# A change to a kernel

A Trainium2 kernel in raw Bass. Each change is traced through the code before it is run; then its result is given, and at the end why.

## The inputs

From the reference program:

~~~python
kernel_name = 'mk_decoder_postln_d4_seqx_r4_43de13'
~~~

The reference program's inputs, by name, type and shape:

~~~text
x: float32 [2, 1024, 256]
ctx_1024: float32 [2, 154, 256]
mask_1xSxS2_ff0: float32 [1, 1024, 154]
L0_attn_Wq: float32 [256, 256]
L0_attn_Wk: float32 [256, 256]
L0_attn_Wv: float32 [256, 256]
L0_attn_Wb: float32 [256, 4]
L0_attn_conv_q: float32 [256, 1, 4]
L0_attn_conv_k: float32 [256, 1, 4]
L0_attn_conv_v: float32 [256, 1, 4]
L0_attn_g: float32 [64]
L0_attn_Wo: float32 [256, 256]
L0_xattn_Wq: float32 [256, 256]
L0_xattn_bq: float32 [256]
L0_xattn_Wk: float32 [256, 16]
L0_xattn_bk: float32 [16]
L0_xattn_Wv: float32 [256, 16]
L0_xattn_bv: float32 [16]
L0_xattn_Wo: float32 [256, 256]
L0_xattn_bo: float32 [256]
L0_ffn_index_b: int32 [512]
L0_ffn_index_t: int32 [512]
L0_ffn_sw1: float32 [128, 256]
L0_ffn_sb1: float32 [128]
L0_ffn_sw2: float32 [128, 256]
L0_ffn_sb2: float32 [128]
L0_ffn_sw3: float32 [256, 128]
L0_ffn_sb3: float32 [256]
L0_ffn_s_ln_g: float32 [128]
L0_ffn_s_ln_b: float32 [128]
L0_ffn_sg_w: float32 [1, 256]
L0_ffn_sg_b: float32 [1]
L0_ffn_eg_w: float32 [8, 256]
L0_ffn_eg_b: float32 [8]
L0_ffn_exp_bias: float32 [8]
L0_ffn_ew1: float32 [8, 128, 256]
L0_ffn_eb1: float32 [8, 128]
L0_ffn_ew2: float32 [8, 128, 256]
L0_ffn_eb2: float32 [8, 128]
L0_ffn_ew3: float32 [8, 256, 128]
L0_ffn_eb3: float32 [8, 256]
L0_ffn_sel_ln_g: float32 [128]
L0_ffn_sel_ln_b: float32 [128]
L1_attn_W_dq: float32 [256, 64]
L1_attn_W_uq: float32 [64, 256]
L1_attn_q_ln_g: float32 [64]
L1_attn_q_ln_b: float32 [64]
L1_attn_W_dkv: float32 [256, 64]
L1_attn_W_ukv: float32 [64, 512]
L1_attn_kv_ln_g: float32 [64]
L1_attn_kv_ln_b: float32 [64]
L1_attn_W_o: float32 [256, 256]
L1_xattn_kernel_q: float32 [1, 1, 256, 256]
L1_xattn_kernel_k: float32 [1, 1, 256, 256]
L1_xattn_kernel_v: float32 [1, 1, 256, 256]
L1_xattn_bias_q: float32 [256]
L1_xattn_bias_k: float32 [256]
L1_xattn_bias_v: float32 [256]
L1_ffn_w_gate: float32 [1024, 256]
L1_ffn_w_up: float32 [1024, 256]
L1_ffn_w_down: float32 [256, 1024]
L2_attn_W_qkv: float32 [768, 256]
L2_attn_W_out: float32 [256, 256]
L2_xattn_Wq: float32 [256, 256]
L2_xattn_bq: float32 [256]
L2_xattn_Wk: float32 [256, 256]
L2_xattn_bk: float32 [256]
L2_xattn_Wv: float32 [256, 256]
L2_xattn_bv: float32 [256]
L2_xattn_Wo: float32 [256, 256]
L2_xattn_bo: float32 [256]
L2_ffn_wqkv: float32 [2, 256, 1536]
L2_ffn_q_scale: float32 [2, 64]
L2_ffn_k_scale: float32 [2, 64]
L2_ffn_wo: float32 [2, 512, 256]
L2_ffn_ln_g: float32 [2, 256]
L2_ffn_ln_b: float32 [2, 256]
L2_ffn_w1: float32 [2, 256, 1364]
L2_ffn_b1: float32 [2, 1364]
L2_ffn_w2: float32 [2, 682, 256]
L2_ffn_b2: float32 [2, 256]
L3_attn_W_in: float32 [256, 1024]
L3_attn_conv_w: float32 [512, 1, 4]
L3_attn_conv_b: float32 [512]
L3_attn_W_out: float32 [512, 256]
L3_xattn_Wq: float32 [256, 256]
L3_xattn_bq: float32 [256]
L3_xattn_Wkv: float32 [256, 512]
L3_xattn_bkv: float32 [512]
L3_xattn_Wo: float32 [256, 256]
L3_xattn_bo: float32 [256]
L3_ffn_Wg: float32 [8, 256]
L3_ffn_W1: float32 [8, 256, 1024]
L3_ffn_b1: float32 [8, 1024]
L3_ffn_W2: float32 [8, 1024, 256]
L3_ffn_b2: float32 [8, 256]
~~~

## The kernel

This version passes the check below. Parts that the changes do not touch are left out, as marked.

~~~python
from contextlib import ExitStack, contextmanager
import numpy as np
import concourse.bass as bass
from concourse import mybir
F32 = mybir.dt.float32
BF16 = mybir.dt.bfloat16
I32 = mybir.dt.int32
U32 = mybir.dt.uint32
ALU = mybir.AluOpType
ACT = mybir.ActivationFunctionType
AX = mybir.AxisListType.X
P = 128
B = 2
S = 1024
D = 256
DC = D // P
TOK = B * S
NT = TOK // P
BLK = 512
# ... lines 20 to 34 left out
    sems = {n: nc.alloc_semaphore(f"{n}_{nc.next_id()}") for n in names}
# ... lines 36 to 38 left out
def sbuf(es, nc, name, shape, dt=F32):
    return es.enter_context(nc.sbuf_tensor(f"{name}_{nc.next_id()}", shape, dt))
# ... lines 41 to 51 left out
def setup(nc, K, w):
    with phase(nc, K.sems, "loaded ones_set masks_set") as (block, s):
        @block.sync
        def _(sp):
            sp.dma_start(K.XT[0][:], w["xT"]).then_inc(s["loaded"], 16)
            sp.dma_start(K.ctxT[:], w["ctxT"]).then_inc(s["loaded"], 16)
            sp.dma_start(K.Xtok[:], w["xtok"]).then_inc(s["loaded"], 16)
            sp.wait_ge(s["loaded"], 16 * 3)
        @block.gpsimd
        def _(pool):
# ... lines 62 to 67 left out
            ones = K.ones[:, 0:P]
# ... lines 69 to 84 left out
def finish(nc, K, wt, src, n_k, bias=None, relu=False):
# ... lines 86 to 146 left out
        def _(pool):
            for t in range(NT) if bias is not None else ():
                pool.tensor_tensor(K.Xtok[:, t, :], K.Xtok[:, t, :], bias, ALU.add).then_inc(s["biased"], 1)
# ... lines 150 to 169 left out
    K.cur = 1 - K.cur
def finish_features(nc, K, wt, src, n_k, bias, res):
    xo = K.XT[1 - K.cur]
    with ExitStack() as es, phase(nc, K.sems, "y_done sum_done turned stats_done std_done tok_done back_turned copied") as (block, s):
# ... lines 174 to 176 left out
        summed = lambda t: K.bank[2 + t % 4][:, 0:D]
        @block.tensor
        def _(pe):
# ... lines 180 to 185 left out
            def turn(p):
# ... lines 187 to 213 left out
        def _(dve):
            def add(j, h):
                dve.wait_ge(s["y_done"], DC * j + h + 1)
                y, old, out = K.bank[h][:], res[:, h, j * BLK:(j + 1) * BLK], rT[:, j % 2, h, :]
                dve.scalar_tensor_tensor(out=out, in0=y, scalar=bias[:, h:h + 1], in1=old, op0=ALU.add, op1=ALU.add).then_inc(s["sum_done"], 1)
# ... lines 219 to 226 left out
            def normalise(p):
# ... lines 228 to 231 left out
                for t in pair(p):
                    dve.tensor_scalar(K.Xtok[:, t, :], summed(t), st[:, t, 0:1], st[:, t, 8:9], ALU.subtract, ALU.mult).then_inc(s["tok_done"], 1)
# ... lines 234 to 245 left out
        def _(act):
            for p in range(NT // 2 + 1):
                if p < NT // 2:
                    act.wait_ge(s["stats_done"], p + 1)
                    act.activation(st[:, 2 * p:2 * p + 2, 8:9], st[:, 2 * p:2 * p + 2, 1:2], ACT.Sqrt, bias=K.eps[:, 0:1]).then_inc(s["std_done"], 1)
                for t in pair(p - 1) if p > 0 else ():
                    act.wait_ge(s["back_turned"], t + 1)
                    act.activation(xo[:, :, t * P:(t + 1) * P], K.bank[6 + t % 2][:, 0:D].rearrange("p (c k) -> p c k", c=2),
                                   ACT.Copy).then_inc(s["copied"], 1)
    K.cur = 1 - K.cur
def project(nc, K, es, n_m, n_k, wt, src, evac_act, evac_dve, n_blk=NB, loads=(), width=lambda j: BLK):
    with phase(nc, K.sems, "loaded done act_out dve_out") as (block, s):
        steps = [(m, j) for m in range(n_m) for j in range(n_blk)]
        @block.sync
        def _(sp):
            for dst, srcd in loads:
                sp.dma_start(dst, srcd).then_inc(s["loaded"], 16)
        @block.tensor
        def _(pe):
            pe.wait_ge(s["loaded"], 16 * len(loads)) if loads else None
# ... lines 266 to 272 left out
        def _(act):
            act.wait_ge(s["loaded"], 16 * len(loads)) if loads else None
# ... lines 275 to 279 left out
        def _(dve):
            dve.wait_ge(s["loaded"], 16 * len(loads)) if loads else None
# ... lines 282 to 285 left out
def load(nc, K, *pairs, later=()):
    K.late_count += 16 * len(later)
    with phase(nc, K.sems, "loaded") as (block, s):
        @block.sync
        def _(sp):
            for dst, src in pairs[0::2]:
                sp.dma_start(dst, src).then_inc(s["loaded"], 16)
            for dst, src in later:
                sp.dma_start(dst, src).then_inc(K.late, 16)
            if pairs:
                sp.wait_ge(s["loaded"], 16 * len(pairs))
        @block.scalar
        def _(act):
            for dst, src in pairs[1::2]:
                act.dma_start(dst, src).then_inc(s["loaded"], 16)
def arrive(nc, K):
    with nc.Block() as block:
        @block.sync
        def _(sp):
            sp.wait_ge(K.late, K.late_count)
def copy_to(dst, bias=None, relu=False):
    def by_act(act, m, j, src):
        if bias is None:
            return act.activation(dst(m, j), src, ACT.Copy)
        return act.activation(dst(m, j), src, ACT.Relu if relu else ACT.Identity, bias=bias(m))
    def by_dve(dve, m, j, src):
        if bias is None:
            return dve.tensor_copy(dst(m, j), src)
        if relu:
            return dve.tensor_scalar(dst(m, j), src, bias(m), 0.0, ALU.add, ALU.max)
        return dve.tensor_scalar(dst(m, j), src, bias(m), None, ALU.add)
# ... lines 317 to 321 left out
def ctx_values(nc, K, V, Wv, bias_row, relu, live=True):
    with phase(nc, K.sems, "done summed") as (block, s):
# ... lines 324 to 343 left out
                    dve.drain()
def L1_xattn_layout(i):
    maskT = np.ascontiguousarray(pad(np.asarray(i["mask_1xSxS2_ff0"])[0].T, 0, 2 * P))
    return {"L1x_Wq": rows(i["L1_xattn_kernel_q"][0, 0]), "L1x_Wk": rows(i["L1_xattn_kernel_k"][0, 0]),
# ... lines 348 to 353 stand in the diff
        bv = sbuf(es, nc, "bv", [P, D])
        maskT = sbuf(es, nc, "maskT", [P, 2, S])
        QT = sbuf(es, nc, "QT", [P, DC, TOK])
        KT = sbuf(es, nc, "KT", [P, DC, B * 256])
# ... lines 358 to 361 left out
        a, v = copy_to(lambda m, j: QT[:, m, j * BLK:(j + 1) * BLK], lambda m: bq[:, m:m + 1], True)
        project(nc, K, es, DC, DC, lambda k, m: Wq[:, k, m * P:(m + 1) * P], block_of(K.XT[K.cur]), a, v)
        arrive(nc, K)
        a, v = copy_to(lambda m, j: KT[:, m, :], lambda m: bk[:, m:m + 1], True)
        project(nc, K, es, DC, DC, lambda k, m: Wk[:, k, m * P:(m + 1) * P],
# ... lines 367 to 372 stand in the diff
                    j, kt = divmod(n, 2)
                    for k in range(DC):
                        last = pe.matmul(K.bank[n][:], KT[:, k, (j // 2) * 256 + kt * P:(j // 2) * 256 + (kt + 1) * P],
                                         QT[:, k, j * BLK:(j + 1) * BLK], start=(k == 0), stop=(k == DC - 1))
                    last.then_inc(s["done"], 1)
            @block.scalar
            def _(act):
                for n in range(2 * NB):
                    act.wait_ge(s["done"], n + 1)
                    j, kt = divmod(n, 2)
                    act.activation(ST[:, kt, j * BLK:(j + 1) * BLK], K.bank[n][:], ACT.Relu, scale=float(D) ** -0.5).then_inc(s["relued"], 1)
# ... lines 384 to 392 left out
HD = D // HEADS
# ... lines 394 to 405 left out
def cross_attention(nc, K, w, pre, scale, alibi=None):
    with ExitStack() as es:
# ... lines 408 to 410 left out
        with ExitStack() as inside:
# ... lines 412 to 416 left out
            with ExitStack() as temp:
# ... lines 418 to 431 left out
                with phase(nc, K.sems, "spread turned out") as (block, s):
                    VbT = Pr[:].rearrange("p (n hk) -> p n hk", hk=HK)
                    @block.vector
                    def _(dve):
                        dve.tensor_scalar(sign[:], K.head_rows[:], -scale, None, ALU.mult)
# ... lines 437 to 473 left out
            with phase(nc, K.sems, names) as (block, s):
# ... lines 475 to 477 left out
                sc = lambda n, g: K.bank[3 * (n % 2) + g]
# ... lines 479 to 481 left out
                def _(pool):
                    def bias(m):
# ... lines 484 to 497 left out
                def _(pe):
# ... lines 499 to 510 left out
                    def turn(n, g):
# ... lines 512 to 634 left out
        load(nc, K, later=((rel[:], w["L3x_rel"]), (slopes[:], spread(w["L3x_slopes"]))))
# ... lines 636 to 640 left out
def L2_xattn(nc, K, w):
    with ExitStack() as es:
# ... lines 643 to 658 left out
        scale = float(D) ** -0.5
# ... lines 660 to 664 left out
            def _(pool):
                pool.memset(PT[:, :, 1, :], 0.0).then_inc(s["zeroed"], 1)
# ... lines 667 to 774 left out
    K.cur = 1 - K.cur
TAPS = 4
# ... lines 777 to 781 left out
def L3_attn(nc, K, w):
    with ExitStack() as es:
        Wout = sbuf(es, nc, "Wout", [P, L3A_M, D])
        Y = sbuf(es, nc, "Y", [P, L3A_M, TOK])
        with ExitStack() as inside:
# ... lines 787 to 789 left out
            H = sbuf(inside, nc, "H", [P, L3A_M, B, TAPS - 1 + S])
# ... lines 791 to 794 left out
            with phase(nc, K.sems, "padded done gated h_done conv_done silu_gated silu_done") as (block, s):
# ... lines 796 to 821 left out
                def _(pool):
                    pool.memset(H[:, :, :, 0:TAPS - 1], 0.0).then_inc(s["padded"], 1)
                    for n, (m, j) in enumerate(steps):
                        pool.wait_ge(s["silu_gated"], n + 1)
                        pool.tensor_tensor(Y[:, m, j * BLK:(j + 1) * BLK], acc[:, n % 2, :], ss[:, n % 2, :], ALU.mult).then_inc(s["silu_done"], 1)
                @block.vector
                def _(dve):
                    def gate(n):
# ... lines 830 to 851 left out
EXPERTS = 8
INTER = 1024
# ... lines 854 to 856 left out
ROUND = 1.5 * 2.0 ** 23
# ... lines 858 to 866 left out
        def _(pool):
            pool.iota(ints[:], pattern=[[1, n]], base=0, channel_multiplier=0).then_inc(s["counted"], 1)
        @block.vector
        def _(dve):
            dve.wait_ge(s["counted"], 1)
            dve.tensor_copy(dst, ints[:])
# ... lines 873 to 927 left out
            def _(act):
                for k in range(len(groups)):
                    act.wait_ge(s["stats_done"], k + 1)
                    v = st[:, k * GT:(k + 1) * GT]
                    act.activation(v[:, :, 8:9], v[:, :, 1:2], ACT.Sqrt, bias=K.eps[:, 0:1]).then_inc(s["std_done"], 1)
# ... lines 933 to 939 left out
def route_tokens(nc, K, w, xT, x_rows, W1, W2, b1, weights_in, slot, ew, token_at, w_at):
    PAIRS = 2 * NT
    with ExitStack() as es:
        Wg = sbuf(es, nc, "Wg", [P, DC, EXPERTS])
# ... lines 944 to 964 left out
        with phase(nc, K.sems, names) as (block, s):
# ... lines 966 to 975 left out
            def _(pool):
                pool.iota(ints[:], pattern=[[1, P]], base=0, channel_multiplier=0).then_inc(s["counted"], 1)
                pool.iota(token_ints[:, 0], pattern=[[1, NT]], base=0, channel_multiplier=0).then_inc(s["counted"], 1)
                pool.iota(token_ints[:, 1], pattern=[[0, NT]], base=0, channel_multiplier=1).then_inc(s["counted"], 1)
# ... lines 980 to 1014 left out
            def _(dve):
                def step(f, *args):
                    f(*args)
                    dve.drain()
# ... lines 1019 to 1044 left out
                total = upto[:, 2]
# ... lines 1046 to 1052 left out
                T, end = tiles[:, 3], upto[:, a]
# ... lines 1054 to 1104 left out
def run_experts(nc, K, x_rows, y_rows, W1, W2, b1, weights_in, token_at, w_at):
    HALF = IC // 2
    TURNS = SLOT_TILES // 3
    with ExitStack() as es:
        Xg = sbuf(es, nc, "x_gathered", [P, 3, D])
        XgT = sbuf(es, nc, "x_gatheredT", [P, 3, DC, P])
        H = K.XT[0][:, 0, 0:INTER]
# ... lines 1112 to 1115 left out
        with phase(nc, K.sems, names) as (block, s):
# ... lines 1117 to 1126 left out
            def _(sp):
                for q in range(3):
                    sp.sem_inc(stored[q], 16)
# ... lines 1130 to 1136 left out
            def _(pe):
# ... lines 1138 to 1145 left out
                def up(i, q, part, at):
# ... lines 1147 to 1150 left out
                    ins.then_inc(s["h_done"], 1)
# ... lines 1152 to 1158 left out
                def down(i, q, at):
# ... lines 1160 to 1164 left out
                    ins.then_inc(s["down_done"], 1)
                def tile(i, q, ahead):
# ... lines 1167 to 1176 left out
                    down(i, q, expert(i, q))
                pe.sem_inc(s["turned"], 2)
                pe.sem_inc(s["down_done"], 1)
# ... lines 1180 to 1191 left out
            def _(dve):
                dve.sem_inc(s["x_out"], 1)
                dve.sem_inc(s["h_out"], 2)
                dve.sem_inc(s["y_out"], 3)
# ... lines 1196 to 1198 left out
                def h_out(i, q, part):
                    dve.wait_ge(s["turned"], i * 6 + 2 * q + part + 1)
                    dve.wait_ge(s["h_done"], i * 6 + 2 * q + part + 1)
                    dve.tensor_copy(H[:, part * BLK:(part + 1) * BLK], K.bank[part][:]).then_inc(s["h_out"], 1)
# ... lines 1203 to 1207 left out
                def tile(i, q, ahead):
# ... lines 1209 to 1212 left out
                    dve.wait_ge(s["down_done"], i * 3 + q + 2)
# ... lines 1214 to 1225 left out
            def _(act):
                act.sem_inc(s["gelu_done"], 2)
                with act.Fori(0, TURNS) as i:
                    for q in range(3):
                        for part in range(2):
                            act.wait_ge(s["down_done"], i * 3 + q + 1)
                            act.wait_ge(s["b_set"], i * 3 + q + 1)
                            act.wait_ge(s["turned"], i * 6 + 2 * q + part + 3)
                            for m in range(HALF):
                                c = part * HALF + m
                                ins = act.activation(HT[:, c, :], K.bank[2 + part][:, m * P:(m + 1) * P], ACT.Gelu, bias=bt[:, q, c:c + 1])
                            ins.then_inc(s["gelu_done"], 1)
INNER = 1024
QCLIP = 1e-5
# ... lines 1240 to 1278 stand in the diff
                    for t in range(NT):
                        pe.wait_ge(s["quantised"], t + 1)
                        if t >= 4:
                            pe.wait_ge(s["out"], t - 3)
# ... lines 1283 to 1290 stand in the diff
                    dve.tensor_reduce(big, K.Xtok[:], AX, ALU.max, apply_absolute_value=True)
                    dve.drain()
                    dve.tensor_scalar(big, big, QCLIP, None, ALU.max)
                    dve.drain()
                    dve.reciprocal(inv, big)
                    dve.tensor_scalar(unit, big, 1.0 / 127.0, None, ALU.mult)
# ... lines 1297 to 1302 stand in the diff
                        if t >= 1:
                            if t >= 3:
# ... lines 1305 to 1388 stand in the diff
                        act.activation(HqT[:, (t - 1) % 2].rearrange("p m k -> p (m k)"), K.bank[4][:].bitcast(BF16)[:, 0:INNER],
# ... lines 1390 to 1420 stand in the diff
def L2_attn(nc, K, w):
    xT = K.XT[K.cur]
    NQ = 2 * DC
    HALF = HPC // 2
    with ExitStack() as es:
        Wo = sbuf(es, nc, "Wo", [P, DC, D])
        OT = sbuf(es, nc, "OT", [P, DC, TOK])
        with ExitStack() as inside:
            W = sbuf(inside, nc, "Wqkv", [P, DC, 3 * D])
# ... lines 1430 to 1435 left out
            load(nc, K, (W[:], w["L2a_W"]), later=((Wo[:], w["L2a_Wo"]),))
            with ExitStack() as inn, phase(nc, K.sems, "done exp_done relu_done out same_set ones_zeroed") as (block, s):
# ... lines 1438 to 1441 left out
                def _(pe):
                    for n, (m, j) in enumerate(steps):
# ... lines 1444 to 1446 left out
                        for k in range(DC):
                            ins = pe.matmul(K.bank[n % 8][:], W[:, k, m * P:(m + 1) * P], xT[:, k, j * BLK:(j + 1) * BLK], start=(k == 0), stop=(k == DC - 1))
# ... lines 1449 to 1458 left out
                def _(dve):
# ... lines 1460 to 1463 left out
                    for n, (m, j) in enumerate(steps):
# ... lines 1465 to 1482 left out
            with phase(nc, K.sems, names) as (block, s):
# ... lines 1484 to 1542 left out
                def _(dve):
                    def output(n):
# ... lines 1545 to 1550 left out
                        dve.reciprocal(den[:], den[:]).then_inc(s["recip_done"], 1)
# ... lines 1552 to 1570 left out
    with phase(nc, K.sems, "step") as (block, s):
# ... lines 1572 to 1649 left out
        def _(pool):
            pool.memset(std[:], 0.0).then_inc(s["prepared"], 1)
            pool.memset(wide[:], 0.0).then_inc(s["prepared"], 1)
            pool.wait_ge(s["prepared"], 2)
            pool.tensor_copy(wide[:, n - 1:n], J[:, 0:1]).then_inc(s["prepared"], 1)
# ... lines 1655 to 1713 left out
    turned = np.roll(np.arange(D).reshape(DC, P), P // 2, axis=1).ravel()
# ... lines 1715 to 1725 left out
        def _(pool):
            for par in range(2):
                pool.memset(V[:, par].rearrange("p c t k -> p (c t k)"), 0.0).then_inc(s["zeroed"], 1)
        @block.tensor
        def _(pe):
            for t in range(NT):
                if t >= 8:
                    pe.wait_ge(s["act_out"] if t % 2 == 0 else s["dve_out"], (t - 8) // 2 + 1)
                pe.matmul(K.bank[t % 8][:, 0:D], cT[:, t * P:(t + 1) * P], ukv[:, D:2 * D], start=True, stop=True).then_inc(s["done"], 1)
# ... lines 1735 to 1748 left out
def L1_attn(nc, K, w):
# ... lines 1750 to 1752 left out
    with ExitStack() as es:
        Wo = sbuf(es, nc, "Wo", [P, DC, D])
        with ExitStack() as inside:
# ... lines 1756 to 1760 left out
            scale = float(HD) ** -0.5
# ... lines 1762 to 1774 left out
                with phase(nc, K.sems, "step") as (block, s):
                    @block.vector
                    def _(dve):
                        dve.tensor_scalar(masked[:], K.above[:], -1.0, None, ALU.mult)
                        dve.tensor_scalar(sign[:], K.head_rows[:], -scale, None, ALU.mult)
# ... lines 1780 to 1804 left out
            with phase(nc, K.sems, names) as (block, s):
                sc = lambda i: K.psum[:, 2 * (i % 2):2 * (i % 2) + 2, :].rearrange("p b k -> p (b k)")
# ... lines 1807 to 1827 left out
                def _(pe):
# ... lines 1829 to 1847 left out
                    def turn(i):
# ... lines 1849 to 1973 left out
        def _(act):
            for t in range(0, NT, 2):
                act.wait_ge(s["turned"], t + 1)
                act.activation(xo[:, :, t * P:(t + 1) * P], K.bank[t % 8][:, 0:D].rearrange("p (c k) -> p c k", c=2), ACT.Copy).then_inc(s["act_out"], 1)
        @block.vector
        def _(dve):
            for t in range(1, NT, 2):
                dve.wait_ge(s["turned"], t + 1)
                dve.tensor_copy(xo[:, :, t * P:(t + 1) * P], K.bank[t % 8][:, 0:D].rearrange("p (c k) -> p c k", c=2)).then_inc(s["dve_out"], 1)
def L0_ffn(nc, K, w):
# ... lines 1984 to 1987 left out
    with ExitStack() as es:
# ... lines 1989 to 1995 left out
        G = sbuf(es, nc, "gates", [P, PT4, L0E + 1])
        home = sbuf(es, nc, "home_row", [P, NT], U32)
        number_experts(nc, K, es, num[:], L0E)
        with ExitStack() as inn:
# ... lines 2000 to 2002 left out
            Wg = sbuf(inn, nc, "Wgate", [P, DC, L0E + 1])
# ... lines 2004 to 2069 left out
                def _(act):
                    for q in range(PT4):
                        act.wait_ge(s["turned"], q + 1)
                        act.activation(XmT[:, :, q * P:(q + 1) * P], K.bank[q][:, 0:D].rearrange("p (c k) -> p c k", c=2), ACT.Copy).then_inc(s["out"], 1)
# ... lines 2074 to 2096 left out
                def _(dve):
                    for n in range(NJ):
                        dve.wait_ge(s["silu_done"], n + 1)
                        dve.scalar_tensor_tensor(out=Z[:, n, :], in0=K.bank[2 * (n % 4) + 1][:], scalar=b2[:, expert(n):expert(n) + 1], in1=sl[:, n % 2, :],
                                                 op0=ALU.add, op1=ALU.mult).then_inc(s["z_done"], 1)
# ... lines 2102 to 2111 left out
                def _(pe):
                    for q in range(PT4):
                        for k in range(DC):
                            ins = pe.matmul(K.bank[0][:, q * 16:q * 16 + L0E + 1], XmT[:, k, q * P:(q + 1) * P], Wg[:, k, :], start=(k == 0), stop=(k == DC - 1))
                    ins.then_inc(s["scored"], 1)
# ... lines 2117 to 2144 left out
                def _(act):
                    act.wait_ge(s["biased"], 1)
                    act.activation(sc[:], sc[:], ACT.Sigmoid).then_inc(s["sigma_done"], 1)
                    act.wait_ge(s["ready"], 1)
                    act.activation(d[:, 1:3, :], d[:, 1:3, :], ACT.Sigmoid).then_inc(s["weights_done"], 1)
# ... lines 2150 to 2169 left out
            def _(act):
                act.wait_ge(s["turned"], 1)
                act.activation(gT[:], K.bank[0][0:L0E + 1, :], ACT.Copy).then_inc(s["turned_out"], 1)
                act.wait_ge(s["stats_done"], 1)
                act.activation(st[:, :, 8:9], st[:, :, 1:2], ACT.Sqrt, bias=K.eps[:, 0:1]).then_inc(s["std_done"], 1)
# ... lines 2175 to 2199 left out
            def _(sp):
                sp.wait_ge(s["added"], PT4 * (L0E + 1) + 1)
                sp.dma_start(pool_of_rows[TOK:TOK + PICKED].rearrange("(q p) d -> p q d", p=P), acc[:]).then_inc(s["stored"], 16)
                sp.wait_ge(s["stored"], 16)
# ... lines 2204 to 2206 left out
            def _(sp):
                sp.dma_start(pool_of_rows[0:TOK].rearrange("(t p) d -> p t d", p=P), K.Xtok[:]).then_inc(s["stored"], 16)
# ... lines 2209 to 2224 left out
def L0_attn(nc, K, w):
    xT = K.XT[K.cur]
    with ExitStack() as es:
# ... lines 2228 to 2230 left out
        with ExitStack() as q_life:
# ... lines 2232 to 2337 left out
                    def _(pe):
                        for t in range(NT):
                            for k in range(DC):
                                ins = pe.matmul(K.bank[0][:, t * L0H:(t + 1) * L0H], xT[:, k, t * P:(t + 1) * P], Wb[:, k, :], start=(k == 0), stop=(k == DC - 1))
                        ins.then_inc(s["done"], 1)
                    @block.scalar
                    def _(act):
                        act.wait_ge(s["done"], 1)
                        act.activation(beta[:], K.bank[0][:, 0:NT * L0H].rearrange("p (t h) -> p t h", h=L0H), ACT.Sigmoid)
# ... lines 2347 to 2383 left out
            with ExitStack() as inn:
# ... lines 2385 to 2387 left out
                M, MT, X = (sbuf(inn, nc, n, [P, 2, GT, P]) for n in ("M", "M_T", "X"))
# ... lines 2389 to 2485 left out
                    pool.tensor_copy(wide[:, NCH - 2:NCH], pick[:]).then_inc(s["step"], 1)
# ... lines 2487 to 2505 left out
                def _(act):
                    for t in range(NT):
                        act.wait_ge(s["wu_done"], t + 1)
                        act.activation(KV[:, t, :], K.bank[t % 2][:], ACT.Copy).then_inc(s["wu_out"], 1)
# ... lines 2510 to 2550 left out
                def _(pe):
                    pe.wait_ge(s["scanned"], 1)
                    for c in range(DC):
                        ins = pe.transpose(K.bank[0][0:NCH, c * P:(c + 1) * P], dC[:, c, :], K.ident[:])
                    ins.then_inc(s["turned"], 1)
            arrive(nc, K)
            with ExitStack() as inn, phase(nc, K.sems, "d_done o_done squared summed root scaled o_normed turned out") as (block, s):
                tmp = sbuf(inn, nc, "tmp", [P, 2, D])
# ... lines 2559 to 2599 left out
                        dve.tensor_tensor(v, v, inner(ms[:, t, :], D // L0H), ALU.mult).then_inc(s["scaled"], 1)
                @block.gpsimd
                def _(pool):
                    for t in range(NT):
                        pool.wait_ge(s["scaled"], t + 1)
                        pool.tensor_tensor(O[:, t, :], O[:, t, :], g4[:], ALU.mult).then_inc(s["o_normed"], 1)
# ... lines 2606 to 2619 left out
LH, LHD = 8, 64
LM = LH * LHD // P
# ... lines 2622 to 2625 left out
def xpos_tables():
    f = np.float32
    half = np.arange(0, LHD, 2, dtype=f)
    inv = f(1.0) / np.power(f(10000.0), half / f(LHD), dtype=f)
# ... lines 2630 to 2634 left out
    scale = np.power(base[None, :], power[:, None], dtype=f)
    scale = np.concatenate([scale, scale], axis=1)
# ... lines 2637 to 2656 left out
        def _(act):
            act.activation(sh[:, 0, 1:], v[:, 0], ACT.Copy)
        @block.vector
        def _(dve):
            dve.tensor_copy(sh[:, 1, 1:], v[:, 1])
def local_qkv(nc, K, tile_of, W, tab, QT, KT, V):
# ... lines 2663 to 2666 left out
    with ExitStack() as es, phase(nc, K.sems, "done squared ss_done root_done clamped r_ready crossed added normed turned t_out v_done v_out") as (block, s):
# ... lines 2668 to 2673 left out
        def _(pe):
# ... lines 2675 to 2686 left out
            def turn(n):
# ... lines 2688 to 2702 left out
        def _(act):
# ... lines 2704 to 2708 left out
            def turned_out(n):
# ... lines 2710 to 2751 left out
def local_attention(nc, K, b, QT, KT, V, window_mask, OT):
    NTB = S // P
    HALVES = LM // 2
    with ExitStack() as es, phase(nc, K.sems, "scored min_done exp_done recip_done normed turned pt_out_even pt_out_odd pv_done out") as (block, s):
# ... lines 2756 to 2765 left out
        def _(pe):
# ... lines 2767 to 2783 left out
            def turn(t, g):
# ... lines 2785 to 2865 left out
        def _(act):
            def exps(t, G):
# ... lines 2868 to 2871 left out
                for hh in range(2):
                    act.wait_ge(s["min_done"], 2 * (HALVES * t + G) + hh + 1)
                    for g in pairs_of(G):
                        h = 2 * g + hh
                        c0 = (g % 2) * 2 * P
                        act.activation(Pr[:, t % 2, h, ks], K.bank[2 * G + hh][:, c0 + ks.start:c0 + ks.stop], ACT.Exp, bias=stat[:, t % 2, 0, h:h + 1],
                                       scale=-1.0, accum_out=stat[:, t % 2, 1, h:h + 1]).then_inc(s["exp_done"], 1)
            def take_turned(n):
# ... lines 2880 to 2883 left out
                act.activation(dst, src, ACT.Copy).then_inc(s["pt_out_odd"], 1)
# ... lines 2885 to 2895 left out
        def _(pe):
            for n, (h, j) in enumerate(steps):
                for k in range(n_k):
                    ins = pe.matmul(K.bank[n][:], wt(k, h), src(k, j), start=(k == 0), stop=(k == n_k - 1))
                ins.then_inc(s["done"], 1)
# ... lines 2901 to 2909 left out
def L2_ffn(nc, K, w):
    x0, x1 = K.XT[K.cur], K.XT[1 - K.cur]
    with ExitStack() as es:
# ... lines 2913 to 2916 left out
        with phase(nc, K.sems, "step") as (block, s):
            @block.vector
            def _(dve):
                dve.tensor_scalar(J[:], J[:], 0.5, None, ALU.mult)
                for i, mask in enumerate((K.below, K.above, K.below, K.above)):
                    dve.tensor_scalar(wm[:, i * P:(i + 1) * P], mask[:], -1.0, None, ALU.mult)
                dve.memset(sh[:, :, 0:1], 0.0)
        h_of = lambda X: lambda k, j: X[:, 0, j * BLK:(j + 1) * BLK] if k == 0 else sh[:, j // 2, (j % 2) * BLK:(j % 2) * BLK + BLK]
        for l in range(L2D):
            X = x0 if l == 0 else x1
            pre = f"L2f{l}_"
            shift_half(nc, K, X, sh)
            with ExitStack() as att:
                OT = sbuf(att, nc, "OT", [P, LM, TOK])
                with ExitStack() as inn:
                    W = sbuf(inn, nc, "Wqkv", [P, DC, 3 * LM * P])
                    tab = sbuf(inn, nc, "tables", [P, 4, S // P, LHD])
                    sc = sbuf(inn, nc, "scales", [P, 4, LHD])
# ... lines 2935 to 2937 left out
                    with phase(nc, K.sems, "step") as (block, s):
                        @block.vector
                        def _(dve):
                            dve.tensor_scalar(sc[:, 0:2, :], sc[:, 0:2, :], -QK_SCALE, None, ALU.mult)
                            dve.drain()
                            for i in range(4):
                                dve.tensor_tensor(tab[:, i], tab[:, i], middle(sc[:, i, :], S // P), ALU.mult)
                    for b in range(B):
                        tile_of = lambda k, t: X[:, 0, b * S + t * P:b * S + (t + 1) * P] if k == 0 else sh[:, b, t * P:(t + 1) * P]
                        local_qkv(nc, K, tile_of, W, tab, QT, KT, V)
# ... lines 2948 to 2953 left out
            with ExitStack() as ff:
# ... lines 2955 to 2957 left out
                with ExitStack() as inn:
# ... lines 2959 to 2969 left out
                    with phase(nc, K.sems, "done gelu_done out") as (block, s):
                        @block.tensor
                        def _(pe):
                            for n, (m, j) in enumerate(steps):
# ... lines 2974 to 2981 left out
                        def _(act):
                            for n, (m, j) in enumerate(steps):
# ... lines 2984 to 2986 left out
                                act.activation(ge[:, n % 2, :], K.bank[2 * (n % 4) + 1][:], ACT.Gelu, bias=b1[:, HC + m:HC + m + 1]).then_inc(s["gelu_done"], 1)
                        @block.vector
                        def _(dve):
                            for n, (m, j) in enumerate(steps):
                                dve.wait_ge(s["gelu_done"], n + 1)
                                dve.scalar_tensor_tensor(out=GT[:, m, j * BLK:(j + 1) * BLK], in0=K.bank[2 * (n % 4)][:], scalar=b1[:, m:m + 1],
                                                         in1=ge[:, n % 2, :], op0=ALU.add, op1=ALU.mult).then_inc(s["out"], 1)
# ... lines 2994 to 2996 left out
                    with phase(nc, K.sems, "step") as (block, s):
                        @block.vector
                        def _(dve):
                            dve.tensor_tensor(x1[:, 0, :], x1[:, 0, :], x0[:, 0, :], ALU.add)
                        @block.gpsimd
                        def _(pool):
                            pool.tensor_tensor(x1[:, 1, :], x1[:, 1, :], x0[:, 1, :], ALU.add)
                    finish_features(nc, K, lambda k, h, j: W2[:, k, h * P:(h + 1) * P], block_of(GT), HIDP // P, b2, x1)
def program(nc, w, out, first=0, last=12):
    with ExitStack() as es:
        K = Fixed()
# ... lines 3008 to 3013 stand in the diff
        K.ones = sbuf(es, nc, "ones", [P, 8 * P])
        K.ident = sbuf(es, nc, "ident", [P, P])
        K.identb = sbuf(es, nc, "identb", [P, P], BF16)
        K.causal_T = sbuf(es, nc, "causal_T", [P, P])
        K.head_cols = sbuf(es, nc, "head_cols", [P, 8, P])
        K.head_rows = sbuf(es, nc, "head_rows", [P, 8])
        K.above = sbuf(es, nc, "above", [P, P], BF16)
        K.below = sbuf(es, nc, "below", [P, P], BF16)
        K.live_keys = sbuf(es, nc, "live_keys", [P, 1])
        K.eps = sbuf(es, nc, "eps", [P, 1])
        K.psum = es.enter_context(nc.psum_tensor("psum", [P, 8, BLK], F32))
        K.bank = [K.psum[:, i, :] for i in range(8)]
# ... lines 3026 to 3028 left out
        if last < len(SUBLAYERS):
            with nc.Block() as block:
                @block.sync
                def _(sp):
                    sp.dma_start(out.rearrange("b (t p) d -> p (b t) d", p=P), K.Xtok[:]).then_inc(K.stored, 16)
                    sp.wait_ge(K.stored, 16)
def layouts(i):
    x = np.asarray(i["x"]).reshape(TOK, D)
    out = {"xT": rows(x.T), "xtok": rows(x)}
    ctx = np.concatenate([pad(np.asarray(i["ctx_1024"])[b].T, 1, 2 * P) for b in range(B)], axis=1)
# ... lines 3039 to 3058 left out
~~~

## The check

Each version is built for the chip and then run in the instruction-level simulator with its race detector on. The run must end, and the outputs must be finite and agree with the reference within bounds. A version can fail by a data race, a semaphore race, a deadlock, NaN or inf, wrong values, a read of memory that it has not written, or a refusal by the build. The simulator fills memory that was never written with NaN and refuses most reads of bytes that still belong to an earlier tile.

## Change 1, to the kernel above

~~~diff
--- before.py
+++ after.py
@@ -348,6 +348,7 @@
             "L1x_Wv": rows(i["L1_xattn_kernel_v"][0, 0]), "L1x_bq": cols(i["L1_xattn_bias_q"]),
             "L1x_bk": cols(i["L1_xattn_bias_k"]), "L1x_bv": np.asarray(i["L1_xattn_bias_v"]), "L1x_maskT": rows(maskT)}
 def L1_xattn(nc, K, w):
+    hold_ffn_weights(nc, K)
     with ExitStack() as es:
         Wq, Wk, Wv = (sbuf(es, nc, n, [P, DC, D]) for n in ("Wq", "Wk", "Wv"))
         bq, bk = (sbuf(es, nc, n, [P, DC]) for n in ("bq", "bk"))
@@ -367,6 +368,9 @@
                 lambda k, j: K.ctxT[:, k].rearrange("p b n -> p (b n)"), a, v, n_blk=1)
         ctx_values(nc, K, V, Wv, bv[:], True)
         with phase(nc, K.sems, "done relued masked") as (block, s):
+            @block.sync
+            def _(sp):
+                issue_ffn_weights(sp, K, w)
             @block.tensor
             def _(pe):
                 for n in range(2 * NB):
@@ -1240,39 +1244,53 @@
 def L1_ffn_layout(i):
     return {"L1f_Wg": rows(np.asarray(i["L1_ffn_w_gate"]).T), "L1f_Wu": rows(np.asarray(i["L1_ffn_w_up"]).T),
             "L1f_Wd": rows(np.asarray(i["L1_ffn_w_down"]).T)}
+def hold_ffn_weights(nc, K):
+    K.held = ExitStack()
+    K.held_W = [sbuf(K.held, nc, f"W{n}", [P, INNER * D // P]) for n in "gud"]
+    K.late_count += 16 * 3
+def issue_ffn_weights(sp, K, w):
+    for i, n in enumerate(("L1f_Wg", "L1f_Wu", "L1f_Wd")):
+        sp.dma_start(K.held_W[i][:], w[n].rearrange("p c n -> p (c n)")).then_inc(K.late, 16)
 def L1_ffn(nc, K, w):
     xT = K.XT[K.cur]
     n_w = INNER * D
+    if K.held is None:
+        hold_ffn_weights(nc, K)
+        with nc.Block() as block:
+            @block.sync
+            def _(sp):
+                issue_ffn_weights(sp, K, w)
+    W = K.held_W
     with ExitStack() as es:
         r = sbuf(es, nc, "sum", [P, NT, D])
         Wq = [sbuf(es, nc, f"W{n}_int", [P, n_w // P], BF16) for n in "gud"]
         wsc = sbuf(es, nc, "w_scale", [P, 3, 3])
         xsc = sbuf(es, nc, "x_scale", [P, NT, 3])
         XqT = sbuf(es, nc, "XqT", [P, DC, TOK], BF16)
+        up_scale, up_down_scale, gate_scale, h_clip = (sbuf(es, nc, n, [P, NT]) for n in ("up_scale", "up_down_scale", "gate_scale", "h_clip"))
+        plus_round, minus_round = (sbuf(es, nc, n, [P, 1]) for n in ("plus_round", "minus_round"))
         with ExitStack() as inside:
-            W = [sbuf(inside, nc, f"W{n}", [P, n_w // P]) for n in "gud"]
             junk = sbuf(inside, nc, "junk", [P, n_w // P])
             tmp = sbuf(inside, nc, "x_scaled", [P, NT, D])
             xq = sbuf(inside, nc, "xq", [P, 2, D], BF16)
-            minus_round = sbuf(inside, nc, "minus_round", [P, 1])
-            with phase(nc, K.sems, "loaded summed total stepped constant quantised turned out") as (block, s):
-                @block.sync
-                def _(sp):
-                    for i, n in enumerate(("L1f_Wg", "L1f_Wu", "L1f_Wd")):
-                        sp.dma_start(W[i][:], w[n].rearrange("p c n -> p (c n)")).then_inc(s["loaded"], 16)
+            with phase(nc, K.sems, "summed total scale_done rounded clipped constant quantised turned out") as (block, s):
                 @block.scalar
                 def _(act):
-                    act.wait_ge(s["loaded"], 48)
+                    act.wait_ge(K.late, K.late_count)
                     for i in range(3):
                         act.activation(junk[:], W[i][:], ACT.Abs, accum_out=wsc[:, i, 0:1]).then_inc(s["summed"], 1)
                         act.drain()
+                    act.wait_ge(s["constant"], 2)
                     for t in range(NT):
                         act.wait_ge(s["turned"], t + 1)
                         act.activation(XqT[:, :, t * P:(t + 1) * P], K.bank[1 + t % 4][:].bitcast(BF16)[:, 0:D].rearrange("p (c k) -> p c k", c=2),
                                        ACT.Copy).then_inc(s["out"], 1)
-                    act.wait_ge(s["constant"], 1)
+                        if t in (4, 7, 10):
+                            i = (t - 4) // 3
+                            act.wait_ge(s["scale_done"], 1)
+                            act.activation(W[i][:], W[i][:], ACT.Identity, bias=plus_round[:, 0:1], scale=wsc[:, i, 2:3]).then_inc(s["rounded"], 1)
                     for i in range(3):
-                        act.wait_ge(s["stepped"], i + 1)
+                        act.wait_ge(s["clipped"], i + 1)
                         act.activation(Wq[i][:], W[i][:], ACT.Identity, bias=minus_round[:, 0:1])
                 @block.tensor
                 def _(pe):
@@ -1283,8 +1301,9 @@
                         for h in range(DC):
                             ins = pe.transpose(K.bank[1 + t % 4][:].bitcast(BF16)[:, h * P:(h + 1) * P], xq[:, t % 2, h * P:(h + 1) * P], K.identb[:])
                         ins.then_inc(s["turned"], 1)
-                    pe.wait_ge(s["summed"], 3)
-                    pe.matmul(K.bank[0][:, 0:3], K.ones[:, 0:P], wsc[:, :, 0], start=True, stop=True).then_inc(s["total"], 1)
+                        if t == 1:
+                            pe.wait_ge(s["summed"], 3)
+                            pe.matmul(K.bank[0][:, 0:3], K.ones[:, 0:P], wsc[:, :, 0], start=True, stop=True).then_inc(s["total"], 1)
                 @block.vector
                 def _(dve):
                     big, inv, unit = (xsc[:, :, i] for i in range(3))
@@ -1297,6 +1316,9 @@
                     dve.drain()
                     dve.tensor_scalar(inv, inv, 127.0, None, ALU.mult)
                     dve.drain()
+                    def clip(i):
+                        dve.wait_ge(s["rounded"], i + 1)
+                        dve.tensor_scalar(W[i][:], W[i][:], ROUND + 1.0, ROUND - 1.0, ALU.min, ALU.max).then_inc(s["clipped"], 1)
                     for t in range(NT + 1):
                         if t < NT:
                             dve.tensor_scalar(tmp[:, t, :], K.Xtok[:, t, :], xsc[:, t, 1:2], ROUND, ALU.mult, ALU.add)
@@ -1305,84 +1327,107 @@
                                 dve.wait_ge(s["turned"], t - 2)
                             dve.drain()
                             dve.tensor_scalar(xq[:, (t - 1) % 2, :], tmp[:, t - 1, :], ROUND, 127.0, ALU.subtract, ALU.min).then_inc(s["quantised"], 1)
-                    dve.wait_ge(s["total"], 1)
-                    dve.tensor_scalar(wsc[:, :, 1], K.bank[0][:, 0:3], 1.0 / n_w, QCLIP, ALU.mult, ALU.max)
+                        if t == 4:
+                            dve.wait_ge(s["total"], 1)
+                            dve.tensor_scalar(wsc[:, :, 1], K.bank[0][:, 0:3], 1.0 / n_w, QCLIP, ALU.mult, ALU.max)
+                            dve.drain()
+                            dve.reciprocal(wsc[:, :, 2], wsc[:, :, 1]).then_inc(s["scale_done"], 1)
+                        if t == 10:
+                            clip(0)
+                        if t == 13:
+                            clip(1)
+                    dve.tensor_scalar(gate_scale[:], xsc[:, :, 2], wsc[:, 0, 1:2], None, ALU.mult)
+                    dve.tensor_scalar(up_scale[:], xsc[:, :, 2], wsc[:, 1, 1:2], None, ALU.mult)
                     dve.drain()
-                    dve.reciprocal(wsc[:, :, 2], wsc[:, :, 1])
+                    dve.reciprocal(h_clip[:], up_scale[:])
+                    dve.tensor_scalar(up_down_scale[:], up_scale[:], wsc[:, 2, 1:2], None, ALU.mult)
                     dve.drain()
-                    for i in range(3):
-                        dve.tensor_scalar(W[i][:], W[i][:], wsc[:, i, 2:3], 1.0, ALU.mult, ALU.min)
-                        dve.drain()
-                        dve.tensor_scalar(W[i][:], W[i][:], -1.0, ROUND, ALU.max, ALU.add).then_inc(s["stepped"], 1)
+                    dve.tensor_scalar(h_clip[:], h_clip[:], QCLIP, None, ALU.mult)
+                    clip(2)
                 @block.gpsimd
                 def _(pool):
                     pool.memset(minus_round[:], -ROUND).then_inc(s["constant"], 1)
+                    pool.memset(plus_round[:], ROUND).then_inc(s["constant"], 1)
         Wg, Wu = (Wq[i][:].rearrange("p (c n) -> p c n", c=DC) for i in range(2))
         Wd = Wq[2][:].rearrange("p (c n) -> p c n", n=D)
-        def quantise(dve, src, tmp, out, sc):
-            dve.tensor_reduce(sc[:, 0:1], src, AX, ALU.max, apply_absolute_value=True)
-            dve.drain()
-            dve.tensor_scalar(sc[:, 0:1], sc[:, 0:1], QCLIP, None, ALU.max)
-            dve.drain()
-            dve.reciprocal(sc[:, 1:2], sc[:, 0:1])
-            dve.tensor_scalar(sc[:, 2:3], sc[:, 0:1], 1.0 / 127.0, None, ALU.mult)
-            dve.drain()
-            dve.tensor_scalar(sc[:, 1:2], sc[:, 1:2], 127.0, None, ALU.mult)
-            dve.drain()
-            dve.tensor_scalar(tmp, src, sc[:, 1:2], ROUND, ALU.mult, ALU.add)
-            dve.drain()
-            return dve.tensor_scalar(out, tmp, ROUND, 127.0, ALU.subtract, ALU.min)
         gate = lambda t, c: K.bank[6 * (t % 2) + c]
-        names = "scaled gate_done up_done silu_done h_done hq_done turned turned_out down_done sum_done"
+        both = lambda b: K.psum[:, b:b + 2, :].rearrange("p c n -> p (c n)")
+        names = "gate_done up_done silu_done h_done unit_done scale_done stepped hq_done turned turned_out down_done down_out"
         with phase(nc, K.sems, names) as (block, s):
-            hsc = sbuf(es, nc, "h_scale", [P, 2, 4])
+            big = sbuf(es, nc, "h_big", [P, 2])
+            unit, inv, out_scale = (sbuf(es, nc, n, [P, 4]) for n in ("h_unit", "h_inverse", "out_scale"))
             G = sbuf(es, nc, "gate", [P, 2, INNER])
-            H = sbuf(es, nc, "h", [P, INNER])
+            H = sbuf(es, nc, "h", [P, 2, INNER])
+            T = sbuf(es, nc, "h_scaled", [P, 2, INNER])
             Hq = sbuf(es, nc, "hq", [P, 2, INNER], BF16)
             HqT = sbuf(es, nc, "hqT", [P, 2, INNER // P, P], BF16)
-            wscale = sbuf(es, nc, "both_scales", [P, NT, 2])
             @block.tensor
             def _(pe):
-                def inner_product(t, part):
-                    if part == 0 and t >= 2:
+                def gate_product(t):
+                    if t >= 2:
                         pe.wait_ge(s["silu_done"], t - 1)
-                    if part == 1 and t >= 1:
+                    for c in range(2):
+                        for k in range(DC):
+                            ins = pe.matmul(gate(t, c)[:], XqT[:, k, t * P:(t + 1) * P], Wg[:, k, c * BLK:(c + 1) * BLK], start=(k == 0), stop=(k == DC - 1))
+                    ins.then_inc(s["gate_done"], 1)
+                def up_product(t):
+                    if t >= 1:
                         pe.wait_ge(s["h_done"], t)
                     for c in range(2):
                         for k in range(DC):
-                            ins = pe.matmul((gate(t, c), K.bank[2 + c])[part][:], XqT[:, k, t * P:(t + 1) * P], (Wg, Wu)[part][:, k, c * BLK:(c + 1) * BLK],
-                                            start=(k == 0), stop=(k == DC - 1))
-                    ins.then_inc((s["gate_done"], s["up_done"])[part], 1)
-                for part in range(2):
-                    inner_product(0, part)
-                for t in range(NT):
-                    if t + 1 < NT:
-                        for part in range(2):
-                            inner_product(t + 1, part)
+                            ins = pe.matmul(K.bank[2 + c][:], XqT[:, k, t * P:(t + 1) * P], Wu[:, k, c * BLK:(c + 1) * BLK], start=(k == 0), stop=(k == DC - 1))
+                    ins.then_inc(s["up_done"], 1)
+                def turn(t):
                     pe.wait_ge(s["hq_done"], t + 1)
                     if t >= 1:
                         pe.wait_ge(s["turned_out"], t)
                     for m in range(INNER // P):
                         ins = pe.transpose(K.bank[4][:].bitcast(BF16)[:, m * P:(m + 1) * P], Hq[:, t % 2, m * P:(m + 1) * P], K.identb[:])
                     ins.then_inc(s["turned"], 1)
+                def down(t):
                     pe.wait_ge(s["turned_out"], t + 1)
                     if t >= 1:
-                        pe.wait_ge(s["sum_done"], t)
+                        pe.wait_ge(s["down_out"], t)
                     for m in range(INNER // P):
                         ins = pe.matmul(K.bank[5][:, 0:D], HqT[:, t % 2, m, :], Wd[:, m, :], start=(m == 0), stop=(m == INNER // P - 1))
                     ins.then_inc(s["down_done"], 1)
+                gate_product(0)
+                up_product(0)
+                gate_product(1)
+                for t in range(NT + 1):
+                    if t + 1 < NT:
+                        up_product(t + 1)
+                    if t >= 1:
+                        turn(t - 1)
+                    if t + 2 < NT:
+                        gate_product(t + 2)
+                    if t >= 1:
+                        down(t - 1)
             @block.scalar
             def _(act):
-                act.wait_ge(s["scaled"], 1)
-                for t in range(NT + 1):
-                    if t < NT:
-                        act.wait_ge(s["gate_done"], t + 1)
-                        if t >= 2:
-                            act.wait_ge(s["h_done"], t - 1)
-                        for c in range(2):
-                            ins = act.activation(G[:, t % 2, c * BLK:(c + 1) * BLK], gate(t, c)[:], ACT.Silu, scale=wscale[:, t, 0:1])
-                        ins.then_inc(s["silu_done"], 1)
-                    if t > 0:
+                def silu(t):
+                    act.wait_ge(s["gate_done"], t + 1)
+                    if t >= 2:
+                        act.wait_ge(s["h_done"], t - 1)
+                    act.activation(G[:, t % 2, :], both(6 * (t % 2)), ACT.Silu, scale=gate_scale[:, t:t + 1]).then_inc(s["silu_done"], 1)
+                def step(t):
+                    act.wait_ge(s["scale_done"], t + 1)
+                    if t >= 2:
+                        act.wait_ge(s["hq_done"], t - 1)
+                    act.activation(T[:, t % 2, :], H[:, t % 2, :], ACT.Identity, bias=plus_round[:, 0:1], scale=inv[:, t % 4:t % 4 + 1]).then_inc(s["stepped"], 1)
+                def down_out(t):
+                    act.wait_ge(s["down_done"], t + 1)
+                    act.wait_ge(s["unit_done"], t + 1)
+                    act.activation(r[:, t, :], K.bank[5][:, 0:D], ACT.Copy, scale=out_scale[:, t % 4:t % 4 + 1]).then_inc(s["down_out"], 1)
+                silu(0)
+                for t in range(NT + 2):
+                    if 1 <= t <= NT:
+                        step(t - 1)
+                    if t >= 2:
+                        down_out(t - 2)
+                    if t + 1 < NT:
+                        silu(t + 1)
+                    if 1 <= t <= NT:
                         act.wait_ge(s["turned"], t)
                         if t >= 3:
                             act.wait_ge(s["down_done"], t - 2)
@@ -1390,31 +1435,42 @@
                                        ACT.Copy).then_inc(s["turned_out"], 1)
             @block.vector
             def _(dve):
-                for i in range(2):
-                    dve.tensor_scalar(wscale[:, :, i], xsc[:, :, 2], wsc[:, i, 1:2], None, ALU.mult)
-                dve.drain()
-                dve.sem_inc(s["scaled"], 1)
-                def total(t):
-                    dve.wait_ge(s["down_done"], t + 1)
-                    dve.scalar_tensor_tensor(out=r[:, t, :], in0=K.bank[5][:, 0:D], scalar=hsc[:, t % 2, 3:4], in1=K.Xtok[:, t, :],
-                                             op0=ALU.mult, op1=ALU.add).then_inc(s["sum_done"], 1)
+                def quantised(t):
+                    dve.wait_ge(s["stepped"], t + 1)
+                    if t >= 2:
+                        dve.wait_ge(s["turned"], t - 1)
+                    dve.tensor_scalar(Hq[:, t % 2, :], T[:, t % 2, :], ROUND, 127.0, ALU.subtract, ALU.min).then_inc(s["hq_done"], 1)
                 for t in range(NT):
                     dve.wait_ge(s["silu_done"], t + 1)
                     dve.wait_ge(s["up_done"], t + 1)
-                    for c in range(2):
-                        ins = dve.scalar_tensor_tensor(out=H[:, c * BLK:(c + 1) * BLK], in0=K.bank[2 + c][:], scalar=wscale[:, t, 1:2],
-                                                       in1=G[:, t % 2, c * BLK:(c + 1) * BLK], op0=ALU.mult, op1=ALU.mult)
-                    ins.then_inc(s["h_done"], 1)
+                    if t >= 2:
+                        dve.wait_ge(s["stepped"], t - 1)
+                    dve.tensor_tensor(H[:, t % 2, :], both(2), G[:, t % 2, :], ALU.mult).then_inc(s["h_done"], 1)
+                    if t >= 1:
+                        quantised(t - 1)
                     dve.drain()
-                    if t >= 2:
-                        dve.wait_ge(s["turned"], t - 1)
-                    quantise(dve, H[:], H[:], Hq[:, t % 2, :], hsc[:, t % 2, :]).then_inc(s["hq_done"], 1)
-                    dve.tensor_scalar(hsc[:, t % 2, 3:4], hsc[:, t % 2, 2:3], wsc[:, 2, 1:2], None, ALU.mult)
+                    dve.tensor_reduce(big[:, t % 2:t % 2 + 1], H[:, t % 2, :], AX, ALU.max, apply_absolute_value=True)
                     dve.drain()
-                    if t >= 1:
-                        total(t - 1)
-                total(NT - 1)
+                    if t >= 4:
+                        dve.wait_ge(s["unit_done"], t - 3)
+                    dve.tensor_scalar(unit[:, t % 4:t % 4 + 1], big[:, t % 2:t % 2 + 1], h_clip[:, t:t + 1], 1.0 / 127.0, ALU.max, ALU.mult)
+                    dve.drain()
+                    dve.reciprocal(inv[:, t % 4:t % 4 + 1], unit[:, t % 4:t % 4 + 1]).then_inc(s["scale_done"], 1)
+                quantised(NT - 1)
+            @block.gpsimd
+            def _(pool):
+                for t in range(NT + 3):
+                    if t < NT:
+                        pool.wait_ge(s["scale_done"], t + 1)
+                        if t >= 4:
+                            pool.wait_ge(s["down_out"], t - 3)
+                        pool.tensor_tensor(out_scale[:, t % 4:t % 4 + 1], unit[:, t % 4:t % 4 + 1], up_down_scale[:, t:t + 1], ALU.mult).then_inc(s["unit_done"], 1)
+                    if t >= 3:
+                        pool.wait_ge(s["down_out"], t - 2)
+                        pool.tensor_tensor(r[:, t - 3, :], r[:, t - 3, :], K.Xtok[:, t - 3, :], ALU.add)
         finish_tokens(nc, K, r)
+    K.held.close()
+    K.held = None
 def L2_attn_layout(i):
     W = np.asarray(i["L2_attn_W_qkv"]).T
     return {"L2a_W": rows(W), "L2a_Wo": rows(np.asarray(i["L2_attn_W_out"]).T)}
@@ -3008,6 +3064,7 @@
         K.sems, K.cur = [], 0
         K.out, K.stored = out, nc.alloc_semaphore("stored")
         K.late, K.late_count = nc.alloc_semaphore("late_weights"), 0
+        K.held = None
         K.XT = [sbuf(es, nc, f"XT{i}", [P, DC, TOK])[:] for i in range(2)]
         K.Xtok = sbuf(es, nc, "Xtok", [P, NT, D])
         K.ctxT = sbuf(es, nc, "ctxT", [P, DC, B, 256])
~~~

### Trace

1. The diff in order.
- `L1_xattn` now starts with `hold_ffn_weights(nc, K)`.
- The score phase of `L1_xattn` ("done relued masked") gains a sync block that runs `issue_ffn_weights(sp, K, w)`.
- New `hold_ffn_weights` allocates three [128, 2048] fp32 tensors in `K.held` and adds 48 to `K.late_count`. New `issue_ffn_weights` issues three DMAs, each adding 16 to `K.late`.
- `L1_ffn` uses `K.held_W`, with a fallback if `K.held` is None. The `loaded` semaphore gives way to `K.late`.
- Weight phase: rounding moves to ScalarE (`rounded`), clipping stays on VectorE (`clipped`), the bank 0 total moves to t == 1, and scale tensors are added.
- Main phase: H and T double-buffered, `both(b)` reads two banks, ScalarE does `step` and `down_out`, GpSimd does `out_scale` and the residual add.
- `K.held.close()` at the end, and `K.held = None` in `program`.

2. Allocation order. `K.held` is entered before the `es` of `L1_xattn`, and closed after the `es` of `L1_ffn` has left. The nesting is last-in first-out. Each held tensor is 2048 x 4 = 8 KiB per partition, 24 KiB in all. In `L1_ffn` the same 24 KiB leave `inside`. The main phase grows by the held 24 KiB, H 4 KiB and T 8 KiB. Fixed tensors (XT 32 KiB, Xtok 16, ctxT 4, ones 4, head_cols 4 and small ones) plus 24 + r 16 + Wq 12 + XqT 8 + G, H, T 24 + Hq, HqT 8 make about 155 KiB of the roughly 208 usable. Space is not the problem.

3. The count in `K.late`. In the passing code `load` does `K.late_count += 16 * len(later)` and in the same call issues `sp.dma_start(dst, src).then_inc(K.late, 16)` for each. Count and issue therefore travel together. The new code splits them: `K.late_count += 16 * 3` stands in `hold_ffn_weights`, while the three DMAs stand in `issue_ffn_weights`. Question: does any wait on `K.late_count` get built between the two calls?

4. Walk of `L1_xattn` in build order:
- `hold_ffn_weights(nc, K)`: let C be the count on entry, so the count becomes C + 48. No DMA.
- lines 358 to 361, left out, presumably hold a load; if it has n late transfers, count and issued both rise by 16n.
- `project(...)` for Q, with no `loads`.
- `arrive(nc, K)`: its body is `sp.wait_ge(K.late, K.late_count)`, and the Python value at that point is C + 48 + 16n.
- `project(...)` for K, then `ctx_values(...)`.
- `with phase(nc, K.sems, "done relued masked")`: only here does `issue_ffn_weights(sp, K, w)` issue the 48.

5. What the semaphore can reach. Increments issued ahead of `arrive` amount to at most C + 16n. The passing version's corresponding wait is for exactly C + 16n. The new wait demands 48 more. The printed increments of `K.late` are those in `load` and in `issue_ffn_weights`. The latter are on the sync queue, after the `arrive` wait in the same program. SP cannot issue an instruction behind a wait it has not passed, so the three DMAs never start. No other engine issues them.

6. Could the wait be met some other way? A fresh `Block` for each phase does not help, since SP must leave the `arrive` block first. The count is a Python integer read when the wait is built, so nothing written later lowers it. The `K.held is None` fallback in `L1_ffn` is not taken and would come later still. A reset of `K.late` or of the count in omitted lines would be unusual; the printed code only sums. Each DMA on `K.late` adds the 16 of its `then_inc` on completion, so there is no surplus. With small numbers, if C = 0 and n = 3, the wait is for 96 and the semaphore stops at 48. This happens on every schedule.

7. Remaining places, weight phase. ScalarE waits `constant` ≥ 2 for both memsets. At t = 4 it waits `scale_done`; VectorE's t = 4 trip waits `total`, which PE issues at its own t == 1 after `summed` 3. ScalarE makes those three increments before its evacuation loop, and PE's t = 0 and 1 need only `quantised` 1 and 2, which VectorE gives by trip 2. VectorE trips 3 and 4 need `turned` 1 and 2, both issued before the PE wait on `summed`. No cycle. `clip(0)` at VectorE trip 10 waits `rounded` 1, made after ScalarE's t = 4, which needs `turned` 5 and hence `quantised` 5 from trip 5. `clip(1)` at trip 13 needs ScalarE's t = 7, and `clip(2)` comes after the loop, with t = 10 behind it. All close.

8. Clip arithmetic: W x 1/scale + ROUND, clamped to ROUND ± 1, then minus ROUND. Rounding before clamping gives the same -1, 0, 1. `h_clip` is QCLIP divided by `up_scale`, since H no longer carries that factor, and `out_scale` = unit x `up_down_scale` restores it.

9. Main phase, PSUM. Gate tiles alternate banks 0-1 and 6-7, up uses 2-3, turn 4, down 5. `both(2)` is VectorE's only PSUM input beside G in SBUF. GpSimd touches `unit`, `up_down_scale`, `out_scale`, `r` and `Xtok`, all in SBUF.

10. Main phase, ordering. For t = 0: silu(0), up, H, `scale_done` 1, step(0), `stepped` 1; VectorE's `quantised(0)` sits in trip 1 after `h_done` 2. That needs silu(1), which ScalarE issues after step(0), and up_product(1), which waits `h_done` 1. PE turn(0) waits `hq_done` 1. No cycle. At t = 2, up_product(2) comes before turn(1), and silu(2) needs gate_product(2), issued after turn(0); consistent. `unit` slots of 4 are guarded by `unit_done` t - 3, and `out_scale` by `down_out` t - 3. The last residual add is at t = 18 and waits `down_out` 16.

11. Weighing. The FFN phases traced show no fault, yet they are not reached. The forecast rests on `arrive` in `L1_xattn`: it waits for 48 increments whose DMAs stand behind it on the same SP queue. This is certain on every schedule and comes before any changed data is used. Sublayers ahead of `L1_xattn` are unchanged. A hang is the expected first failure.

Verdict before the run: it deadlocks (chance of passing: 3 in 100).

### Result

The version deadlocked.

~~~text
DeadlockException: Deadlock detected!
simulate(): machine quiescent with 5 timeline(s) still parked — deadlock:
  Core 0: SP waits for an instruction of its own.
  The program has branches, so an instruction said to be still to come may never run.
  Core 0: SP is stuck at I-15660 (UnconditionalBranch): late_weights (Sem101) is 480 and must be >= 528. SP I-15766 (DMACopy, kernel.py:1253) would add 16, but comes 9 instructions after this wait, on the same engine; 26 more instructions would add to it.
  Core 0: PE is stuck at I-15664 (EventSemaphore, just before kernel.py:270): barrier_Pool_Activation_PE_DVE_SP_release (Sem97) is 0 and must be >= 1. PL I-15671 (EventSemaphore) would add 4, but comes 1 instruction after I-15670, where PL is stuck; 71 more instructions would add to it.
  Core 0: ACT is stuck at I-15662 (EventSemaphore, just before kernel.py:310): barrier_Pool_Activation_PE_DVE_SP_release (Sem97) is 0 and must be >= 1. PL I-15671 (EventSemaphore) would add 4, but comes 1 instruction after I-15670, where PL is stuck; 71 more instructions would add to it.
  Core 0: PL is stuck at I-15670 (EventSemaphore): barrier_Pool_Activation_PE_DVE_SP_gather (Sem96) is 3 and must be >= 4. SP I-15667 (Drain) would add 1, but comes 1 instruction after I-15660, where SP is stuck; 284 more instructions would add to it.
  ... the rest is left out
~~~

## Trying a fix

Step 5 of the trace found this fault. SP is parked in `arrive` with `late_weights` at 480 against 528; the missing 48 are the three transfers of `issue_ffn_weights`, the first of them I-15766, all behind that wait. The count must rise where they are issued, which covers the fallback too.

~~~diff
--- before.py
+++ after.py
@@ -1248,6 +1248,6 @@
     K.held = ExitStack()
     K.held_W = [sbuf(K.held, nc, f"W{n}", [P, INNER * D // P]) for n in "gud"]
+def issue_ffn_weights(sp, K, w):
     K.late_count += 16 * 3
-def issue_ffn_weights(sp, K, w):
     for i, n in enumerate(("L1f_Wg", "L1f_Wu", "L1f_Wd")):
         sp.dma_start(K.held_W[i][:], w[n].rearrange("p c n -> p (c n)")).then_inc(K.late, 16)
~~~

`arrive` in `L1_xattn` then waits for 480, which the semaphore reaches, and the wait in `L1_ffn` is built after the issue and still includes the 48. No space is added. The addition is right only if the sync body is run once, before `L1_ffn` is built, which is likely. The FFN phases, never reached so far, could hide a race or a rounding difference; their waits close when recounted. Chance of passing: 87 in 100.

The patched version passed the check.

The run confirms the patch (not run on a chip): it cures the fault and adds no order. It also bears out that the sync body is run once, in time for the wait in `L1_ffn`. The transfers and their overlap are kept, so nothing is given up. The `K.held is None` branch gets its count the same way; this run takes the other path. "The first of them" is likely, but the message only says that I-15766 "would add 16".

## Why change 1 failed

A wait must not count increments that can be issued only after it has passed; here they stand behind it on its own queue. The rule comes from the code and the message. Before the change, `load` raised the count and issued the DMAs in the same call, so no `arrive` could be built between them.

A chip would very likely hang too (not run): its SP sequencer would hold at the same unsatisfiable wait, a cause of hangs that the Trainium skill's page on debugging hangs lists.

The trace in hindsight. The forecast was right, and steps 4 and 5 decided it. Step 6's 96 against 48 was an example with assumed values. Two statements in step 10 are false. "silu(1), which ScalarE issues after step(0)": `silu(t + 1)` at t = 0 issues it before, and step(0) comes at t = 1. "gate_product(2), issued after turn(0)": PE issues it in trip 0, while turn(0) is in trip 1. Neither touches the cause. Step 4's load and step 6's dismissal of a reset rested on left-out lines; the message settles the reset. That the FFN phases have no cycle is supported by the patched version, which keeps them.

To carry over. When a change splits raising a cumulative semaphore count from issuing the DMAs it stands for, list every wait built between the two that reads the count. Such a wait can never be met if the DMAs come after it on its own queue, or if the queue that issues them must first wait for the waiting engine, as at a barrier.
